# A change to a kernel

A Trainium2 kernel in raw Bass. Each change is traced through the code before it is run; then its result is given, and at the end why.

## The reference

~~~python
import numpy as np
import jax
import jax.numpy as jnp
def _softmax(x, axis=-1):
    return jax.nn.softmax(x, axis=axis)
def _gelu(x):
    return jax.nn.gelu(x, approximate=True)
def _silu(x):
    return jax.nn.silu(x)
def _sigmoid(x):
    return jax.nn.sigmoid(x)
def _layernorm(x, axis=-1, eps=1e-05):
    m = jnp.mean(x, axis=axis, keepdims=True)
    v = jnp.var(x, axis=axis, keepdims=True)
    return (x - m) / jnp.sqrt(v + eps)
def _scatter_add(tgt, idx, src, axis=0):
    return tgt.at[idx].add(src)
def _segment_sum(src, seg, n):
    return jax.ops.segment_sum(src, seg, n)
kernel_name = 'mk_adj_preln_d1_adj_r2_415518'
def setup_inputs(seed: int=0):
    np.random.seed(seed)
    _w = jnp.asarray
    def _rec_inputs():
        import jax
        import jax.numpy as jnp
        _gk = jax.random.key(seed)
        x = -0.0005207 + 1.001 * jax.random.normal(jax.random.fold_in(_gk, 1), (8192, 256), jnp.float32)
        _a = jax.random.bernoulli(jax.random.fold_in(_gk, 2), 0.000976562, (8192, 8192))
        _a = jnp.logical_or(_a, jnp.eye(8192, dtype=bool))
        _af = _a.astype(jnp.float32)
        _af = _af * jax.random.uniform(jax.random.fold_in(_gk, 3), (8192, 8192), jnp.float32, 0.05, 1)
        adj = _af
        return (x, adj)
    x, adj = _rec_inputs()
    def _L0_gnn_setup():
        import jax, jax.numpy as jnp
        import numpy as np
        N = 2048
        IN_F = 256
        OUT_F = 256
        key = jax.random.key(seed)
        k1, k2, k3, k4 = jax.random.split(key, 4)
        x = jax.random.normal(k1, (N, IN_F), dtype=jnp.float32)
        adj = jax.random.uniform(k2, (N, N), dtype=jnp.float32)
        bound = 1.0 / np.sqrt(IN_F)
        W = jax.random.uniform(k3, (OUT_F, IN_F), minval=-bound, maxval=bound, dtype=jnp.float32)
        b = jax.random.uniform(k4, (OUT_F,), minval=-bound, maxval=bound, dtype=jnp.float32)
        return {'x': x, 'adj': adj, 'W': W, 'b': b}
    _L0_gnn_all = _L0_gnn_setup()
    _L0_gnn_in = {k: v for k, v in _L0_gnn_all.items() if k in ('W', 'b')}
    del _L0_gnn_all
    return {'x': x, 'adj': adj, 'L0_gnn_W': _L0_gnn_in['W'], 'L0_gnn_b': _L0_gnn_in['b']}
def reference(x, adj, L0_gnn_W, L0_gnn_b):
    import jax
    import jax.numpy as jnp
    def _L0_gnn_ref(x, adj, W, b):
        import jax, jax.numpy as jnp
        import numpy as np
        N = 2048
        IN_F = 256
        OUT_F = 256
        adj_hat = adj + jnp.eye(adj.shape[0], dtype=adj.dtype)
        d = 1.0 / jnp.sqrt(adj_hat.sum(axis=1))
        norm_adj = d[:, None] * adj_hat * d[None, :]
        h = norm_adj @ x
        return h @ W.T + b
    h = jnp.maximum(_layernorm(x, axis=-1), 0.0)
    x = x + _L0_gnn_ref(h, adj, L0_gnn_W, L0_gnn_b)
    return x
_drawn_inputs = setup_inputs
def setup_inputs(seed=0):
    import zlib
    import numpy as np
    out = dict(_drawn_inputs(seed))
    spreads = {}
    factors = {}
    for name, (base, spread) in spreads.items():
        noise = np.random.default_rng([zlib.crc32(name.encode()), seed]).standard_normal(out[name].shape)
        drawn = base * np.exp(spread * noise) if base else spread * noise
        out[name] = jnp.asarray(drawn.astype(out[name].dtype))
    for name, factor in factors.items():
        out[name] = (out[name] * factor).astype(out[name].dtype)
    return out
~~~

## The kernel

This version passes the check below. Lines that stand in the diff are not repeated here, as marked.

~~~python
from contextlib import ExitStack
import concourse.bass as bass
from concourse import mybir
P = 128
N = 8192
F = 256
R = 512
C = R // P
BLOCKS = N // R
GROUP = 4
GROUPS = BLOCKS // GROUP
BODY = 4
AHEAD = C * BODY
ROW_BODIES = BLOCKS // BODY
LN_EPS = 1e-5
# ... lines 16 to 22 stand in the diff
        self.row0 = GROUP * group
        self.bodies = sum(n for _, n in loops)
        self.t_units = sum(kind.count("T") * n for kind, n in loops)
        self.n_units = sum(kind.count("N") * n for kind, n in loops)
        self.t_first = GROUP * group if second else 0
# ... lines 28 to 44 stand in the diff
        bodies += GROUP * ph.bodies
        t += GROUP * ph.t_units
# ... lines 47 to 52 stand in the diff
    PHASES = phases()
    FIRST, SECOND = PHASES[:GROUPS], PHASES[GROUPS:]
    base_dram = nc.dram_tensor("base_dram", (BLOCKS, P, C, F), f32)
    ctx = ExitStack()
    with ctx:
        def sb(name, shape, dt=f32):
            return ctx.enter_context(nc.sbuf_tensor(name, shape, dt))
        def pb(name, shape):
            return ctx.enter_context(nc.psum_tensor(name, shape, f32))
        def sem(name):
            return ctx.enter_context(nc.semaphore(name))
        G = sb("G", [P, N // P, GW], f32r)
        raw = [sb(f"raw{s}", [P, C, R]) for s in range(BODY)]
        a_hi = sb("a_hi", [P, C, R], f32r)
        a_lo = sb("a_lo", [P, C, R], f32r)
        wt = sb("wt", [P, 2, F])
        bias_all = sb("bias_all", [P, F])
        ident = sb("ident", [P, P])
        zeros = sb("zeros", [P, P], f32r)
        minus_half = sb("minus_half", [P, C])
        x_in = sb("x_in", [P, C, F])
        x_bias = sb("x_bias", [P, C, F])
        h = sb("h", [P, C, F])
        h_t = sb("h_t", [P, 2, R])
        stats = sb("stats", [P, C, 6])
        meanvar = sb("meanvar", [P, C, 2])
        var_eps = sb("var_eps", [P, C])
        rstd = sb("rstd", [P, C])
# ... lines 81 to 96 stand in the diff
        tile_used = sem("tile_used")
        const_in = sem("const_in")
        ident0 = sem("ident0")
        const_ready = sem("const_ready")
        x_here = sem("x_here")
        x_free = sem("x_free")
        stats_ready = sem("stats_ready")
        pool_step = sem("pool_step")
        h_ready = sem("h_ready")
        tr_ready = sem("tr_ready")
        ht_ready = sem("ht_ready")
        g_ready = sem("g_ready")
        g_used = sem("g_used")
        act_sums = sem("act_sums")
# ... lines 111 to 117 stand in the diff
        base_here = sem("base_here")
        acc_free = sem("acc_free")
        scaled_ready = sem("scaled_ready")
        out_ready = sem("out_ready")
        out_stored = sem("out_stored")
        pool_gate = sem("pool_gate")
        dve_gate = sem("dve_gate")
        def gate(eng, signal):
            eng.sem_inc(signal, 1)
        block = ctx.enter_context(nc.Block())
        @block.sync
        def _(sp):
            sp.dma_start(wt[:, :, :], w_t).then_inc(const_in, 16)
            sp.dma_start(bias_all[:, :], bias[0:1, :].broadcast_to([P, F])).then_inc(const_in, 16)
            def load(ph, row, kind, body, t0, n0, i):
                t, n = t0 + i * kind.count("T"), n0 + i * kind.count("N")
                for s, what in enumerate(kind):
                    unit = BODY * body + s
# ... lines 136 to 156 stand in the diff
            pool.memset(minus_half[:, :], -0.5)
            pool.memset(zeros[:, :].bitcast(f32), 0.0)
            pool.memset(G[:, :, F:F + 2].bitcast(f32), 1.0)
            pool.wait_ge(ident0, 1)
            pool.affine_select(out=ident[:, :], in_=ident[:, :], compare_op=ALU.not_equal, fill=1.0, base=0,
# ... lines 162 to 213 stand in the diff
            def units(ph, row, kind, body, t0, n0, i):
                t = ph.t_before + ph.t_units * row + t0 + i * kind.count("T")
                n = n0 + i * kind.count("N")
                for s, what in enumerate(kind):
                    act.wait_ge(raw_in[s], 16 * (body + 1))
                    if what == "T":
                        for b in range(C):
                            act.wait_ge(tile_used, C * t + b + 1)
                            nc.scalar.copy(a_hi[:, b, :], raw[s][:, b, :]).then_inc(act_done, 1)
                        t = t + 1
                    else:
                        for c in range(C // 2):
# ... lines 226 to 264 stand in the diff
                    if what == "T":
                        for b in range(C):
                            dve.wait_ge(act_done, AHEAD + C * (BODY * body + s) + b + 1)
                            nc.vector.tensor_tensor(a_lo[:, b, :], raw[s][:, b, :], a_hi[:, b, :].bitcast(f32),
                                                    ALU.subtract).then_inc(dve_done, 1)
                    else:
                        dve.wait_ge(raw_in[s], 16 * (body + 1))
# ... lines 272 to 411 stand in the diff
    from concourse.bass_utils import run_bass_kernel_spmd
    x, adj = np.asarray(x), np.asarray(adj)
    W, b = np.asarray(L0_gnn_W), np.asarray(L0_gnn_b)
    x_rows = np.ascontiguousarray(x.reshape(BLOCKS, C, P, F).transpose(0, 2, 1, 3))
    adj_t = np.ascontiguousarray(adj.reshape(BLOCKS, R, BLOCKS, C, P).transpose(0, 2, 4, 3, 1))
    adj_n = np.ascontiguousarray(adj.reshape(BLOCKS, C, P, BLOCKS, R).transpose(0, 3, 2, 1, 4))
    w_t = np.ascontiguousarray(W.T.reshape(2, P, F).transpose(1, 0, 2))
    bias = np.ascontiguousarray(b.reshape(1, F))
    given = {"x_rows": x_rows, "adj_t": adj_t, "adj_n": adj_n, "w_t": w_t, "bias": bias}
    nc = bacc.Bacc("TRN2", target_bir_lowering=False, num_devices=1)
    args = [nc.dram_tensor(name, a.shape, mybir.dt.from_np(a.dtype), kind="ExternalInput").ap()
            for name, a in given.items()]
    out = nc.dram_tensor("out_rows", x_rows.shape, mybir.dt.float32, kind="ExternalOutput").ap()
    gnn_kernel(nc, *args, out)
    r = run_bass_kernel_spmd(nc, [given], core_ids=[0])
    got = r.results[0]["out_rows"]
    return np.ascontiguousarray(got.transpose(0, 2, 1, 3).reshape(N, F))
~~~

## The check

Each version is built for the chip and then run in the instruction-level simulator with its race detector on. The run must end, and the outputs must be finite and agree with the reference within bounds. A version can fail by a data race, a semaphore race, a deadlock, NaN or inf, wrong values, a read of memory that it has not written, or a refusal by the build. The simulator fills memory that was never written with NaN and refuses most reads of bytes that still belong to an earlier tile.

## Change 1, to the kernel above

~~~diff
--- before.py
+++ after.py
@@ -16,7 +16,8 @@
 GW = 2 * F + 2
 SUMMED = F + 2
 SUM4, MIX4, MUL4 = "NNNN", "TNTN", "TTTT"
-PASS1_LOOPS = [[(SUM4, 2), (SUM4, 2)], [(MIX4, 2), (SUM4, 2)], [(MIX4, 2), (MIX4, 2)], [(MIX4, 2), (MUL4, 2)]]
+PASS1_LOOPS = [[(SUM4, 2), (SUM4, 2)], [(MIX4, 1), (MIX4, 1), (SUM4, 2)],
+               [(MIX4, 2), (MIX4, 2)], [(MIX4, 2), (MUL4, 2)]]
 class Phase:
     def __init__(self, second, group, loops, bodies_before, t_before, rows_before, acc_before):
         self.second, self.group, self.loops = second, group, loops
@@ -28,17 +29,20 @@
         self.n_first = GROUP * group
         self.bodies_before, self.t_before = bodies_before, t_before
         self.rows_before, self.acc_before = rows_before, acc_before
-    def parts(self):
-        body = t = n = 0
-        for kind, count in self.loops:
-            yield kind, count, body, t, n
-            body += count
-            t += count * kind.count("T")
-            n += count * kind.count("N")
+    def loop(self, k, row):
+        found = []
+        for j in (range(1) if k == 0 else range(1, len(self.loops))):
+            before = self.loops[:j]
+            found.append((*self.loops[j], self.bodies_before + self.bodies * row + sum(n for _, n in before),
+                          sum(n * what.count("T") for what, n in before),
+                          sum(n * what.count("N") for what, n in before)))
+        return found
+    def at(self, row):
+        return self.row0 + row
 def phases():
     found, bodies, t, rows, acc = [], 0, 0, 0, 0
     plans = [(False, g, PASS1_LOOPS[g]) for g in range(GROUPS)]
-    plans += [(True, g, [(MUL4, GROUPS - g)]) for g in range(GROUPS)]
+    plans += [(True, g, [(MUL4, 1), (MUL4, GROUPS - g - 1)][:GROUPS - g]) for g in range(GROUPS)]
     for second, g, loops in plans:
         ph = Phase(second, g, loops, bodies, t, rows, acc)
         found.append(ph)
@@ -47,6 +51,11 @@
         rows += GROUP
         acc += GROUP if ph.t_units else 0
     return found
+def each_row(eng, plan, step):
+    for ph, behind in zip(plan, [*plan[1:], None]):
+        with eng.Fori(0, GROUP - 1) as row:
+            step(ph, row, ph, row + 1)
+        step(ph, GROUP - 1, behind, 0)
 def gnn_kernel(nc, x_rows, adj_t, adj_n, w_t, bias, out_rows):
     f32, f32r = mybir.dt.float32, mybir.dt.float32r
     ALU, ACT, AX = mybir.AluOpType, mybir.ActivationFunctionType, mybir.AxisListType.X
@@ -81,16 +90,16 @@
         newton = sb("newton", [P, C])
         sums = sb("sums", [P, C, BLOCKS])
         total = sb("total", [P, C])
-        total2 = sb("total2", [P, C])
+        d_row = sb("d_row", [P, C])
         d_all = sb("d_all", [P, N // P])
         part = sb("part", [P, C, SUMMED])
         g_all = sb("g_all", [P, C, F])
         base_in = x_in
         scaled = h
         result = g_all
-        acc = pb("acc", [P, C, 512])
-        tr_ps = pb("tr_ps", [P, 2, 512])
-        g_ps = pb("g_ps", [P, 2, 512])
+        acc = pb("acc", [P, 2 * C, 512])
+        tr_ps = acc[:, C:C + 2, :]
+        g_ps = acc[:, C + 2:C + 4, :]
         raw_in = [sem(f"raw_in{s}") for s in range(BODY)]
         act_done = sem("act_done")
         dve_done = sem("dve_done")
@@ -111,7 +120,8 @@
         sums_free = sem("sums_free")
         total_ready = sem("total_ready")
         d_ready = sem("d_ready")
-        dve_step = sem("dve_step")
+        stats_step = sem("stats_step")
+        g_added = sem("g_added")
         G_ready = sem("G_ready")
         base_ready = sem("base_ready")
         base_stored = sem("base_stored")
@@ -136,21 +146,22 @@
                     sp.wait_ge(act_done, C * unit + C)
                     sp.wait_ge(dve_done, C * unit + C)
                     if what == "T":
-                        src = adj_t[bass.ds(ph.row0 + row, 1), bass.ds(ph.t_first + t, 1), :, :, :]
+                        src = adj_t[bass.ds(ph.at(row), 1), bass.ds(ph.t_first + t, 1), :, :, :]
                         t = t + 1
                     else:
-                        src = adj_n[bass.ds(ph.row0 + row, 1), bass.ds(ph.n_first + n, 1), :, :, :]
+                        src = adj_n[bass.ds(ph.at(row), 1), bass.ds(ph.n_first + n, 1), :, :, :]
                         n = n + 1
                     sp.dma_start(raw[s][:, :, :], src.rearrange("a b p c j -> (a b p) c j")).then_inc(raw_in[s], 16)
             for ph in PHASES:
                 with sp.Fori(0, GROUP) as row:
                     if not ph.second:
-                        sp.wait_ge(x_free, ph.rows_before + row + 1)
-                        sp.dma_start(x_in[:, :, :], x_rows[bass.ds(ph.row0 + row, 1), :, :, :].rearrange(
+                        sp.wait_ge(x_free, ph.at(row) + 1)
+                        sp.dma_start(x_in[:, :, :], x_rows[bass.ds(ph.at(row), 1), :, :, :].rearrange(
                             "a p c f -> (a p) c f")).then_inc(x_here, 16)
-                    for kind, count, body0, t0, n0 in ph.parts():
-                        with sp.Fori(0, count) as i:
-                            load(ph, row, kind, ph.bodies_before + ph.bodies * row + body0 + i, t0, n0, i)
+                    for k in range(2):
+                        for kind, count, body, t0, n0 in ph.loop(k, row):
+                            with sp.Fori(0, count) as i:
+                                load(ph, row, kind, body + i, t0, n0, i)
         @block.gpsimd
         def _(pool):
             pool.memset(ident[:, :], 0.0).then_inc(ident0, 1)
@@ -162,52 +173,68 @@
                                pattern=[[-1, P]], channel_multiplier=1).then_inc(const_ready, 1)
             pool.wait_ge(const_ready, 1)
             pool.wait_ge(const_in, 32)
-            STEPS = 10
+            NORM_STEPS, ROW_STEPS = 6, 10
             def rsqrt(step, out, v):
                 step(pool.tensor_tensor(out, v, minus_half[:, :], ALU.pow))
                 step(pool.tensor_tensor(newton[:, :], out, out, ALU.mult))
                 step(pool.tensor_tensor(newton[:, :], newton[:, :], v, ALU.mult))
                 step(pool.tensor_scalar(newton[:, :], newton[:, :], -0.5, 1.5, ALU.mult, ALU.add))
                 return pool.tensor_tensor(out, out, newton[:, :], ALU.mult)
-            for ph in FIRST:
-                with pool.Fori(0, GROUP) as row:
-                    done = [0]
-                    at = ph.rows_before + row
-                    def step(ins):
-                        done[0] += 1
-                        ins.then_inc(pool_step, 1)
-                        pool.wait_ge(pool_step, at * STEPS + done[0])
-                        gate(pool, pool_gate)
-                    pool.wait_ge(stats_ready, at + 1)
+            bias_c = bias_all[:, :].rearrange("p (a f) -> p a f", a=1).broadcast_to([P, C, F])
+            def normalise(at, step, first_one=False):
+                pool.wait_ge(stats_ready, at + 1)
+                gate(pool, pool_gate)
+                step(pool.tensor_scalar(var_eps[:, :], meanvar[:, :, 1], LN_EPS, None, ALU.add))
+                step(rsqrt(step, rstd[:, :], var_eps[:, :]))
+                if not first_one:
+                    pool.wait_ge(tr_ready, at)
                     gate(pool, pool_gate)
-                    step(pool.tensor_scalar(var_eps[:, :], meanvar[:, :, 1], LN_EPS, None, ALU.add))
-                    step(rsqrt(step, rstd[:, :], var_eps[:, :]))
-                    for c in range(C):
-                        last = pool.tensor_scalar(h[:, c, :], x_in[:, c, :], meanvar[:, c, 0:1], rstd[:, c:c + 1],
-                                                  ALU.subtract, ALU.mult)
-                    last.then_inc(h_ready, 1)
-                    bias_c = bias_all[:, :].rearrange("p (a f) -> p a f", a=1).broadcast_to([P, C, F])
-                    pool.tensor_tensor(x_bias[:, :, :], x_in[:, :, :], bias_c, ALU.add).then_inc(x_free, 1)
-                    pool.wait_ge(total_ready, at + 1)
-                    rsqrt(step, total2[:, :], total[:, :]).then_inc(d_ready, 1)
-                    assert done[0] == STEPS
-                    pool.wait_ge(base_ready, at + 1)
+                for c in range(C):
+                    last = pool.tensor_scalar(h[:, c, :], x_in[:, c, :], meanvar[:, c, 0:1], rstd[:, c:c + 1],
+                                              ALU.subtract, ALU.mult)
+                last.then_inc(h_ready, 1)
+            def add_bias():
+                pool.tensor_tensor(x_bias[:, :, :], x_in[:, :, :], bias_c, ALU.add).then_inc(x_free, 1)
+            def first(ph, row, behind, row_behind):
+                done = [0]
+                at = ph.at(row)
+                def step(ins):
+                    done[0] += 1
+                    ins.then_inc(pool_step, 1)
+                    pool.wait_ge(pool_step, NORM_STEPS + at * ROW_STEPS + done[0])
                     gate(pool, pool_gate)
-                    pool.dma_start(base_dram[bass.ds(at, 1), :, :, :].rearrange("a p c f -> (a p) c f"),
-                                   x_bias[:, :, :]).then_inc(base_stored, 16)
-                    pool.wait_ge(base_stored, 16 * at + 16)
-            for ph in SECOND:
-                with pool.Fori(0, GROUP) as row:
-                    at = ph.row0 + row
-                    pool.wait_ge(out_ready, at + 1)
-                    gate(pool, pool_gate)
-                    pool.dma_start(base_in[:, :, :], base_dram[bass.ds(at, 1), :, :, :].rearrange(
-                        "a p c f -> (a p) c f")).then_inc(base_here, 16)
-                    pool.wait_ge(out_ready, at + 2)
-                    gate(pool, pool_gate)
-                    pool.dma_start(out_rows[bass.ds(at, 1), :, :, :].rearrange("a p c f -> (a p) c f"),
-                                   result[:, :, :]).then_inc(out_stored, 16)
-                    pool.wait_ge(out_stored, 16 * at + 16)
+                pool.wait_ge(total_ready, at + 1)
+                rsqrt(step, d_row[:, :], total[:, :]).then_inc(d_ready, 1)
+                if not behind.second:
+                    normalise(behind.at(row_behind), step)
+                pool.wait_ge(base_ready, at + 1)
+                gate(pool, pool_gate)
+                pool.dma_start(base_dram[bass.ds(at, 1), :, :, :].rearrange("a p c f -> (a p) c f"),
+                               x_bias[:, :, :]).then_inc(base_stored, 16)
+                pool.wait_ge(base_stored, 16 * at + 16)
+                if not behind.second:
+                    add_bias()
+                    assert done[0] == ROW_STEPS
+            def second(ph, row, behind, row_behind):
+                at = ph.at(row)
+                pool.wait_ge(out_ready, at + 1)
+                gate(pool, pool_gate)
+                pool.dma_start(base_in[:, :, :], base_dram[bass.ds(at, 1), :, :, :].rearrange(
+                    "a p c f -> (a p) c f")).then_inc(base_here, 16)
+                pool.wait_ge(out_ready, at + 2)
+                gate(pool, pool_gate)
+                pool.dma_start(out_rows[bass.ds(at, 1), :, :, :].rearrange("a p c f -> (a p) c f"),
+                               result[:, :, :]).then_inc(out_stored, 16)
+                pool.wait_ge(out_stored, 16 * at + 16)
+            at_start = [0]
+            def start_step(ins):
+                at_start[0] += 1
+                ins.then_inc(pool_step, 1)
+                pool.wait_ge(pool_step, at_start[0])
+            normalise(0, start_step, True)
+            add_bias()
+            assert at_start[0] == NORM_STEPS
+            each_row(pool, PHASES, lambda ph, *rest: (second if ph.second else first)(ph, *rest))
         @block.scalar
         def _(act):
             act.sem_inc(act_done, AHEAD)
@@ -226,39 +253,35 @@
                             nc.scalar.activation(raw[s][:, c, :], raw[s][:, c, :], ACT.Copy,
                                                  accum_out=sums[:, c, bass.ds(n, 1)]).then_inc(act_done, 2)
                         n = n + 1
-            for ph in FIRST:
-                with act.Fori(0, GROUP) as row:
-                    at = ph.rows_before + row
-                    for k, (kind, count, body0, t0, n0) in enumerate(ph.parts()):
-                        if n0 == 0 and "N" in kind:
-                            act.wait_ge(sums_free, at + 1)
-                        with act.Fori(0, count) as i:
-                            units(ph, row, kind, ph.bodies_before + ph.bodies * row + body0 + i, t0, n0, i)
-                        if k == 0:
-                            act.wait_ge(tr_ready, at + 1)
-                            nc.scalar.activation(h_t[:, 0, :], tr_ps[:, 0, :], ACT.Relu)
-                            nc.scalar.activation(h_t[:, 1, :], tr_ps[:, 1, :], ACT.Relu).then_inc(ht_ready, 1)
-            for ph in SECOND:
-                with act.Fori(0, GROUP) as row:
-                    at = ph.row0 + row
-                    for kind, count, body0, t0, n0 in ph.parts():
-                        with act.Fori(0, count) as i:
-                            units(ph, row, kind, ph.bodies_before + ph.bodies * row + body0 + i, t0, n0, i)
+            def loops(ph, row, k):
+                for kind, count, body, t0, n0 in ph.loop(k, row):
+                    if k == 0 and not ph.second:
+                        act.wait_ge(sums_free, ph.at(row) + 1)
+                    with act.Fori(0, count) as i:
+                        units(ph, row, kind, body + i, t0, n0, i)
+            def step(ph, row, behind, row_behind):
+                at = ph.at(row)
+                loops(ph, row, 1)
+                if not ph.second:
+                    act.wait_ge(tr_ready, at + 1)
+                    nc.scalar.activation(h_t[:, 0, :], tr_ps[:, 0, :], ACT.Relu)
+                    nc.scalar.activation(h_t[:, 1, :], tr_ps[:, 1, :], ACT.Relu).then_inc(ht_ready, 1)
+                if behind:
+                    loops(behind, row_behind, 0)
+                if ph.second:
                     act.wait_ge(tile_used, C * (ph.t_before + ph.t_units * (row + 1)) + C)
                     act.wait_ge(out_ready, at + 1)
                     for c in range(C):
-                        nc.scalar.activation(scaled[:, c, :], acc[:, c, F:2 * F], ACT.Copy,
+                        nc.scalar.activation(scaled[:, c, :], acc[:, bass.ds(C * (row % 2) + c, 1), F:2 * F], ACT.Copy,
                                              scale=d_all[:, bass.ds(C * at + c, 1)]).then_inc(scaled_ready, 1)
+            loops(PHASES[0], 0, 0)
+            each_row(act, PHASES, step)
         @block.vector
         def _(dve):
             dve.sem_inc(dve_done, AHEAD)
             dve.sem_inc(acc_free, C)
             for buffer_free in (x_free, g_used, sums_free, out_ready):
                 dve.sem_inc(buffer_free, 1)
-            def steps(ph):
-                return 3 if ph.t_units else 2
-            def steps_before(ph):
-                return GROUP * sum(steps(p) for p in FIRST[:ph.group])
             def units(ph, row, kind, body, t0, n0, i):
                 n = n0 + i * kind.count("N")
                 for s, what in enumerate(kind):
@@ -272,140 +295,146 @@
                         nc.vector.tensor_reduce(sums[:, C // 2:C, bass.ds(n, 1)], raw[s][:, C // 2:C, :], AX,
                                                 ALU.add).then_inc(dve_done, C)
                         n = n + 1
-            for ph in FIRST:
-                with dve.Fori(0, GROUP) as row:
-                    done = [0]
-                    at = ph.rows_before + row
-                    def step(ins):
-                        done[0] += 1
-                        ins.then_inc(dve_step, 1)
-                        dve.wait_ge(dve_step, steps_before(ph) + row * steps(ph) + done[0])
-                    dve.wait_ge(x_here, 16 * at + 16)
+            def loops(ph, row, k):
+                for kind, count, body, t0, n0 in ph.loop(k, row):
+                    with dve.Fori(0, count) as i:
+                        units(ph, row, kind, body + i, t0, n0, i)
+            def statistics(at):
+                dve.wait_ge(x_here, 16 * at + 16)
+                for c in range(C):
+                    last = nc.vector.bn_stats(stats[:, c, :], x_in[:, c, :])
+                last.then_inc(stats_step, 1)
+                dve.wait_ge(stats_step, at + 1)
+                gate(dve, dve_gate)
+                for c in range(C):
+                    last = nc.vector.bn_aggr(meanvar[:, c, :], stats[:, c, :])
+                last.then_inc(stats_ready, 1)
+            def row_sums(ph, row):
+                row_done = AHEAD + C * BODY * (ph.bodies_before + ph.bodies * (row + 1))
+                dve.wait_ge(act_done, row_done)
+                dve.wait_ge(dve_done, row_done)
+                nc.vector.tensor_reduce(total[:, :], sums[:, :, 0:ph.n_units], AX, ALU.add).then_inc(sums_free, 1)
+                dve.wait_ge(sums_free, ph.at(row) + 2)
+                if ph.t_units:
+                    dve.wait_ge(tile_used, C * (ph.t_before + ph.t_units * (row + 1)) + C)
                     for c in range(C):
-                        last = nc.vector.bn_stats(stats[:, c, :], x_in[:, c, :])
-                    step(last)
-                    gate(dve, dve_gate)
-                    for c in range(C):
-                        last = nc.vector.bn_aggr(meanvar[:, c, :], stats[:, c, :])
-                    last.then_inc(stats_ready, 1)
-                    for kind, count, body0, t0, n0 in ph.parts():
-                        with dve.Fori(0, count) as i:
-                            units(ph, row, kind, ph.bodies_before + ph.bodies * row + body0 + i, t0, n0, i)
-                    row_done = AHEAD + C * BODY * (ph.bodies_before + ph.bodies * (row + 1))
-                    dve.wait_ge(act_done, row_done)
-                    dve.wait_ge(dve_done, row_done)
-                    nc.vector.tensor_reduce(total[:, :], sums[:, :, 0:ph.n_units], AX, ALU.add).then_inc(sums_free, 1)
-                    dve.wait_ge(sums_free, at + 2)
-                    if ph.t_units:
-                        dve.wait_ge(tile_used, C * (ph.t_before + ph.t_units * (row + 1)) + C)
-                        for c in range(C):
-                            nc.vector.tensor_copy(part[:, c, :], acc[:, c, 0:SUMMED]).then_inc(acc_free, 1)
-                        dve.wait_ge(acc_free, C * (ph.acc_before + row + 2))
-                        nc.vector.scalar_tensor_tensor(out=total[:, :], in0=part[:, :, F], scalar=1.0,
-                                                       in1=total[:, :], op0=ALU.add, op1=ALU.add).then_inc(total_ready, 1)
-                    else:
-                        nc.vector.tensor_scalar(total[:, :], total[:, :], 1.0, None, ALU.add).then_inc(total_ready, 1)
-                    dve.wait_ge(d_ready, at + 1)
-                    step(nc.vector.tensor_copy(d_all[:, bass.ds(C * at, C)], total2[:, :]))
-                    dve.wait_ge(g_ready, at + 1)
-                    for c in range(C):
-                        g_c = g_ps[:, c // 2, F * (c % 2):F * (c % 2) + F]
-                        nc.vector.tensor_scalar(g_all[:, c, :], g_c, total2[:, c:c + 1], None, ALU.mult)
-                        last = nc.vector.tensor_scalar(G[:, bass.ds(C * at + c, 1), 0:F], g_c, total2[:, c:c + 1], None, ALU.mult)
-                    last.then_inc(g_used, 1)
-                    dve.wait_ge(g_used, at + 2)
-                    nc.vector.tensor_tensor(G[:, bass.ds(C * at, C), F + 2:GW], g_all[:, :, :],
-                                            G[:, bass.ds(C * at, C), 0:F].bitcast(f32), ALU.subtract).then_inc(G_ready, 1)
-                    if ph.t_units:
-                        step(nc.vector.tensor_tensor(g_all[:, :, :], g_all[:, :, :], part[:, :, 0:F], ALU.add))
-                    dve.wait_ge(x_free, at + 2)
-                    for c in range(C):
-                        last = nc.vector.scalar_tensor_tensor(out=x_bias[:, c, :], in0=g_all[:, c, :],
-                                                              scalar=total2[:, c:c + 1], in1=x_bias[:, c, :],
-                                                              op0=ALU.mult, op1=ALU.add)
-                    last.then_inc(base_ready, 1)
-                    assert done[0] == steps(ph)
-            for ph in SECOND:
-                with dve.Fori(0, GROUP) as row:
-                    at = ph.row0 + row
-                    for kind, count, body0, t0, n0 in ph.parts():
-                        with dve.Fori(0, count) as i:
-                            units(ph, row, kind, ph.bodies_before + ph.bodies * row + body0 + i, t0, n0, i)
-                    dve.wait_ge(base_here, 16 * at + 16)
-                    for c in range(C):
-                        dve.wait_ge(scaled_ready, C * at + c + 1)
-                        nc.vector.scalar_tensor_tensor(out=scaled[:, c, :], in0=acc[:, c, 0:F],
-                                                       scalar=d_all[:, bass.ds(C * at + c, 1)], in1=scaled[:, c, :],
-                                                       op0=ALU.mult, op1=ALU.add).then_inc(acc_free, 1)
+                        nc.vector.tensor_copy(part[:, c, :], acc[:, c, 0:SUMMED]).then_inc(acc_free, 1)
                     dve.wait_ge(acc_free, C * (ph.acc_before + row + 2))
-                    nc.vector.tensor_tensor(result[:, :, :], scaled[:, :, :], base_in[:, :, :],
-                                            ALU.add).then_inc(out_ready, 1)
+                    nc.vector.scalar_tensor_tensor(out=total[:, :], in0=part[:, :, F], scalar=1.0, in1=total[:, :],
+                                                   op0=ALU.add, op1=ALU.add).then_inc(total_ready, 1)
+                else:
+                    nc.vector.tensor_scalar(total[:, :], total[:, :], 1.0, None, ALU.add).then_inc(total_ready, 1)
+            def finish_first(ph, row):
+                at = ph.at(row)
+                dve.wait_ge(d_ready, at + 1)
+                nc.vector.tensor_copy(d_all[:, bass.ds(C * at, C)], d_row[:, :])
+                dve.wait_ge(g_ready, at + 1)
+                for c in range(C):
+                    g_c = g_ps[:, c // 2, F * (c % 2):F * (c % 2) + F]
+                    nc.vector.tensor_scalar(g_all[:, c, :], g_c, d_row[:, c:c + 1], None, ALU.mult)
+                    last = nc.vector.tensor_scalar(G[:, bass.ds(C * at + c, 1), 0:F], g_c, d_row[:, c:c + 1], None, ALU.mult)
+                last.then_inc(g_used, 1)
+                dve.wait_ge(g_used, at + 2)
+                nc.vector.tensor_tensor(G[:, bass.ds(C * at, C), F + 2:GW], g_all[:, :, :],
+                                        G[:, bass.ds(C * at, C), 0:F].bitcast(f32), ALU.subtract).then_inc(G_ready, 1)
+                if ph.t_units:
+                    nc.vector.tensor_tensor(g_all[:, :, :], g_all[:, :, :], part[:, :, 0:F], ALU.add).then_inc(g_added, 1)
+                    dve.wait_ge(g_added, ph.acc_before + row + 1)
+                dve.wait_ge(x_free, at + 2)
+                for c in range(C):
+                    last = nc.vector.scalar_tensor_tensor(out=x_bias[:, c, :], in0=g_all[:, c, :],
+                                                          scalar=d_row[:, c:c + 1], in1=x_bias[:, c, :],
+                                                          op0=ALU.mult, op1=ALU.add)
+                last.then_inc(base_ready, 1)
+            def finish_second(ph, row):
+                at = ph.at(row)
+                dve.wait_ge(base_here, 16 * at + 16)
+                for c in range(C):
+                    dve.wait_ge(scaled_ready, C * at + c + 1)
+                    nc.vector.scalar_tensor_tensor(out=scaled[:, c, :], in0=acc[:, bass.ds(C * (row % 2) + c, 1), 0:F],
+                                                   scalar=d_all[:, bass.ds(C * at + c, 1)], in1=scaled[:, c, :],
+                                                   op0=ALU.mult, op1=ALU.add).then_inc(acc_free, 1)
+                dve.wait_ge(acc_free, C * (ph.acc_before + row + 2))
+                nc.vector.tensor_tensor(result[:, :, :], scaled[:, :, :], base_in[:, :, :],
+                                        ALU.add).then_inc(out_ready, 1)
+            def step(ph, row, behind, row_behind):
+                loops(ph, row, 1)
+                if not ph.second:
+                    row_sums(ph, row)
+                    if not behind.second:
+                        statistics(behind.at(row_behind))
+                if behind:
+                    loops(behind, row_behind, 0)
+                (finish_second if ph.second else finish_first)(ph, row)
+            statistics(0)
+            loops(PHASES[0], 0, 0)
+            each_row(dve, PHASES, step)
         @block.tensor
         def _(pe):
             pe.sem_inc(tile_used, C)
             pe.wait_ge(const_ready, 1)
             pe.wait_ge(const_in, 32)
-            def products(ph, kind, body, t0, i):
-                t = t0 + i * kind.count("T")
+            def mm(out, stationary, moving, start=False):
+                return nc.tensor.matmul(out, stationary, moving, start=start, stop=False, skip_group_check=True)
+            def open_banks(bank, freed):
+                for c in range(C):
+                    pe.wait_ge(acc_free, freed + c + 1)
+                    mm(acc[:, bank + c, 0:2], zeros[:, :], zeros[:, 0:2], start=True)
+            def products(ph, kind, bank, body, t):
                 for s in [s for s, what in enumerate(kind) if what == "T"]:
                     for b in range(C):
-                        k = C * (ph.t_first + t) + b
+                        Gb = G[:, bass.ds(C * (ph.t_first + t) + b, 1), :]
                         pe.wait_ge(dve_done, AHEAD + C * (BODY * body + s) + b + 1)
                         for c in range(C):
-                            hi = a_hi[:, b, P * c:P * c + P]
-                            lo = a_lo[:, b, P * c:P * c + P]
+                            hi, lo = a_hi[:, b, P * c:P * c + P], a_lo[:, b, P * c:P * c + P]
                             if ph.second:
-                                Gk = G[:, bass.ds(k, 1), :]
-                                pe_mm(acc[:, c, 0:F], hi, Gk[:, :, 0:F])
-                                pe_mm(acc[:, c, F:2 * F], hi, Gk[:, :, F + 2:GW])
-                                last = pe_mm(acc[:, c, 0:F], lo, Gk[:, :, 0:F])
+                                mm(acc[:, bank + c, 0:F], hi, Gb[:, :, 0:F])
+                                mm(acc[:, bank + c, F:2 * F], hi, Gb[:, :, F + 2:GW])
+                                last = mm(acc[:, bank + c, 0:F], lo, Gb[:, :, 0:F])
                             else:
-                                Gk = G[:, bass.ds(k, 1), :]
-                                pe_mm(acc[:, c, 0:SUMMED], hi, Gk[:, :, 0:SUMMED])
-                                pe_mm(acc[:, c, 0:F], hi, Gk[:, :, F + 2:GW])
-                                last = pe_mm(acc[:, c, 0:SUMMED], lo, Gk[:, :, 0:SUMMED])
+                                mm(acc[:, c, 0:SUMMED], hi, Gb[:, :, 0:SUMMED])
+                                mm(acc[:, c, 0:F], hi, Gb[:, :, F + 2:GW])
+                                last = mm(acc[:, c, 0:SUMMED], lo, Gb[:, :, 0:SUMMED])
                         last.then_inc(tile_used, 1)
                     t = t + 1
-                return last
-            def pe_mm(out, stationary, moving, start=False):
-                return nc.tensor.matmul(out, stationary, moving, start=start, stop=False, skip_group_check=True)
-            def open_banks(count):
-                for c in range(C):
-                    pe.wait_ge(acc_free, count + c + 1)
-                    pe_mm(acc[:, c, 0:2], zeros[:, :], zeros[:, 0:2], start=True)
+            def loops(ph, row, k, bank):
+                for kind, count, body, t0, n0 in ph.loop(k, row):
+                    if "T" in kind:
+                        with pe.Fori(0, count) as i:
+                            products(ph, kind, bank, body + i, t0 + i * kind.count("T"))
             for ph in FIRST:
+                if ph.group:
+                    pe.wait_ge(G_ready, GROUP * ph.group - 1)
                 with pe.Fori(0, GROUP) as row:
-                    at = ph.rows_before + row
+                    at = ph.at(row)
+                    if ph.t_units:
+                        open_banks(0, C * (ph.acc_before + row))
+                    loops(ph, row, 0, 0)
                     pe.wait_ge(h_ready, at + 1)
                     for k in range(2):
                         for c in range(C):
                             last = nc.tensor.transpose(tr_ps[:, k, P * c:P * c + P], h[:, c, P * k:P * k + P], ident[:, :])
                     last.then_inc(tr_ready, 1)
-                    if ph.t_units:
-                        open_banks(C * (ph.acc_before + row))
-                        if ph.group:
-                            pe.wait_ge(G_ready, GROUP * ph.group)
-                    parts = list(ph.parts())
-                    for j, (kind, count, body0, t0, n0) in enumerate(parts):
-                        if "T" in kind:
-                            with pe.Fori(0, count) as i:
-                                products(ph, kind, ph.bodies_before + ph.bodies * row + body0 + i, t0, i)
-                        if j == 0:
-                            pe.wait_ge(ht_ready, at + 1)
-                            pe.wait_ge(g_used, at + 1)
-                            for c in range(C):
-                                for k in range(2):
-                                    last = nc.tensor.matmul(g_ps[:, c // 2, F * (c % 2):F * (c % 2) + F],
-                                                            h_t[:, k, P * c:P * c + P], wt[:, k, :],
-                                                            start=(k == 0), stop=(k == 1))
-                            last.then_inc(g_ready, 1)
-            pe.wait_ge(G_ready, BLOCKS)
+                    if ph.group:
+                        pe.wait_ge(G_ready, GROUP * ph.group)
+                    loops(ph, row, 1, 0)
+                    pe.wait_ge(ht_ready, at + 1)
+                    pe.wait_ge(g_used, at + 1)
+                    for c in range(C):
+                        for k in range(2):
+                            last = nc.tensor.matmul(g_ps[:, c // 2, F * (c % 2):F * (c % 2) + F],
+                                                    h_t[:, k, P * c:P * c + P], wt[:, k, :],
+                                                    start=(k == 0), stop=(k == 1))
+                    last.then_inc(g_ready, 1)
+            pe.wait_ge(acc_free, C * (SECOND[0].acc_before + 1))
             for ph in SECOND:
-                with pe.Fori(0, GROUP) as row:
-                    open_banks(C * (ph.acc_before + row))
-                    for kind, count, body0, t0, n0 in ph.parts():
-                        with pe.Fori(0, count) as i:
-                            products(ph, kind, ph.bodies_before + ph.bodies * row + body0 + i, t0, i)
+                with pe.Fori(0, GROUP // 2) as pair:
+                    for side in range(2):
+                        row = 2 * pair + side
+                        open_banks(C * side, C * (ph.acc_before + row - 1))
+                        loops(ph, row, 0, C * side)
+                        pe.wait_ge(G_ready, BLOCKS)
+                        loops(ph, row, 1, C * side)
 def kernel(x, adj, L0_gnn_W, L0_gnn_b):
     import numpy as np
     import concourse.bacc as bacc
~~~

### Trace

1. The diff, hunk by hunk.
- `PASS1_LOOPS`: group 1 becomes `(MIX4,1),(MIX4,1),(SUM4,2)`.
- `Phase.loop(k,row)` replaces `parts`; `at(row)` is added; pass-2 plans split off a one-body first loop.
- `each_row` runs rows 0..2 in a loop and row 3 in Python, handing over the row behind.
- `total2` becomes `d_row`; `acc` grows to 8 banks, with `tr_ps` as banks 4-5 and `g_ps` as banks 6-7.
- `dve_step` is replaced by `stats_step` and `g_added`.
- SP: body indices and `x_free` index only.
- Pool: normalise for the next row moves ahead of the base store; `pool_step` has a new count.
- ACT and DVE: loop 0 of the next row runs before the current row is finished; pass 2 reads bank `C * (row % 2) + c`.
- PE: loop 0 precedes the transposes, the G product follows loop 1, and pass 2 alternates bank halves.

2. Do the unit counts still cover the matrix? Group 1 has bodies 1+1+2=4, T=2+2=4, N=2+2+8=12, as before. Its second MIX4 gets t0=2, n0=2, and SUM4 gets n0=4, ending at column 11. Pass-2 group g has 1+(3-g) bodies from `t_first`=4g; group 3 slices to a single loop, so `loop(1,row)` is empty. Counts agree, and PSUM stays at 4+2+2=8 banks.

3. Does PE read a G block too early? `pe.wait_ge(G_ready, GROUP * ph.group - 1)` gives 3, 7, 11. Loop 0 T blocks are 0-1 in group 1, and 0-3 in groups 2 and 3: all ready. Then `GROUP * ph.group` precedes loop 1. Pass-2 loop 0 uses blocks 0-3 on group 0, before `pe.wait_ge(G_ready, BLOCKS)`; the later groups come after that wait. Closed.

4. Can the row 3 to row 4 handover lock? DVE at row 3: loop 1, `row_sums(3)`, `statistics(4)`, loop 0 of row 4, `finish_first(3)`. Statistics needs x_here=80; SP loads it once x_free>=5, and 1 plus add_bias(0..3) is 5, the last issued by Pool in `first` of row 2 after base_ready 3, which `finish_first(2)` gave. Loop 0 of row 4 needs a_hi from ACT, which reaches it after row 3's Relu, and PE, which reaches it after row 3's g matmuls. PE's wait for G_ready 3 was met by row 2. `finish_first(3)` then gives G_ready 4, on which PE waits only after loop 0 and the transposes. h_ready 5 comes from normalise(4), before Pool waits on base_ready 4. No cycle. Row 15 goes the same way: acc_free 52 is reached in `row_sums(15)`, ahead of DVE's pass-2 loop 0, and G_ready 16 is wanted only after PE's loop 0.

5. Pool counts: startup makes 1+4+1=6 steps; each row 4+6=10. The waits are 6+10*at+done, and row 15 makes only its four with the assertion skipped. x_bias: `add_bias` follows the `base_stored` wait. h: `pool.wait_ge(tr_ready, at)` holds until the earlier row's transposes end. newton: d_row's final multiply reads it, and normalise passes a completion wait on later Pool work on the same partitions before rewriting it.

6. Can `statistics(at+1)` overwrite meanvar while normalise(at) reads it? It waits for x_here of at+1, whose load waited x_free>=at+2, incremented by add_bias(at), after normalise(at). Closed. d_row is rewritten by Pool only after base_ready of the previous row, after DVE's last d_row read. total is rewritten in the next `row_sums`, after `finish_first` waited d_ready. part is read in `finish_first(at)` by the instruction that increments `g_added`, and DVE waits for that before `row_sums(at+1)`.

7. sums: ACT's loop 0 of the next row waits `sums_free` >= at+1 for that row; initial 1 plus one per reduce fits, and DVE's own writes follow its reduce and the `sums_free` wait.

8. The removed step after `nc.vector.tensor_copy(d_all...)`: is d_all read before it lands? A following DVE instruction signals g_used, DVE waits g_used at+2, then signals G_ready; the Trainium skill's VectorE page makes the next op start only after the pipe empties, and its PSUM page calls the VectorE queue strict FIFO. ACT reads d_all only after tile_used for tiles PE issued after G_ready 16. The true read-after-write, g_all plus part, keeps `g_added`: acc_before+row+1, first 1, last 12.

9. Pass-2 banks. Finished rows m give acc_free=4+4m. Row 0: acc_before 12, the extra wait is 52, so all twelve accumulating first rows are evacuated. Row 1 opens banks 4-7 with waits 49..52. Is anyone still reading tr_ps or g_ps? PE passed ht_ready 16 and, in row 0, G_ready 16, which DVE signals after its g_used wait. Row 2 opens bank 0 at 53: row 0's bank 0 freed. Row 15 opens at 4*(24+3-1)+1=105, i.e. row 13's bank 4. Parity carries over groups, since each has four rows. On the Trainium skill's PSUM page first_mm clears the whole bank of bits in the written quadrants; the zeros matmul covers 128 partitions, so old transpose data is overwritten. ACT reads bank c before scaled_ready and DVE reads it after, so no two engines meet in one bank.

10. Pass-2 drain: ACT waits for row tiles after loop 0 of the next row; PE can run that loop because it needs only the row two earlier freed. DVE does the same loop, then waits base_here and scaled_ready. out_ready runs 1, 2, ... and Pool stores result before the next base load, so result and base_in cannot be overrun. x_in's reuse as base_in follows base_ready 16.

11. Operands: in `acc[:, bass.ds(C * (row % 2) + c, 1), 0:F]` a unit middle dimension stands beside a 2-D operand, as in the existing G writes, and one PSUM input is used per VectorE op. Whether the builder lowers `%` on a loop index is not shown; nothing printed opposes it. `tr_ps` and `g_ps` are sliced views of in-bounds banks.

12. No fault remains. The riskiest new access is PE opening banks 4-7 for pass-2 row 1, closed by `pe.wait_ge(G_ready, BLOCKS)` in row 0 after the `ht_ready` wait. The forecast is a pass, with the modulo index as residual doubt.

Verdict before the run: it passes the check (chance of passing: 83 in 100).

### Result

The version passed the check.

## Why change 1 passed

A near version failed with a data race:

~~~text
RaceCondition: Single-core race (core 0)
WRITE(h) without proper synchronization with prior op READ(h) which is PE instruction #1, but this WRITE is only synchronized with PE instructions through #0.
Prior Instruction I-8017 :  PE Matmult wait:S[h_ready]>=R[PE_tmp_8014] out=[dt.float32@acc_set+2048:[[4096, 128], [1, 128]]] in=[dt.float32@ident_set:[[128, 128], [1, 128]], dt.float32@h_set:[[1024, 128], [1, 128]]] start_tensor_calc=True stop_tensor_calc=True is_transpose=True tile_size=(128, 128) tile_position=(0, 0) 
[cut]
~~~

From that version to this one (the hunks that bear on the fault; 5 others are left out):

~~~diff
--- before.py
+++ after.py
@@ -178,9 +182,12 @@
                 return pool.tensor_tensor(out, out, newton[:, :], ALU.mult)
             bias_c = bias_all[:, :].rearrange("p (a f) -> p a f", a=1).broadcast_to([P, C, F])
-            def normalise(at, step):
+            def normalise(at, step, first_one=False):
                 pool.wait_ge(stats_ready, at + 1)
                 gate(pool, pool_gate)
                 step(pool.tensor_scalar(var_eps[:, :], meanvar[:, :, 1], LN_EPS, None, ALU.add))
                 step(rsqrt(step, rstd[:, :], var_eps[:, :]))
+                if not first_one:
+                    pool.wait_ge(tr_ready, at)
+                    gate(pool, pool_gate)
                 for c in range(C):
                     last = pool.tensor_scalar(h[:, c, :], x_in[:, c, :], meanvar[:, c, 0:1], rstd[:, c:c + 1],
@@ -225,5 +232,5 @@
                 ins.then_inc(pool_step, 1)
                 pool.wait_ge(pool_step, at_start[0])
-            normalise(0, start_step)
+            normalise(0, start_step, True)
             add_bias()
             assert at_start[0] == NORM_STEPS
~~~

The easiest place to break is the reuse of `h`. `first` now calls `normalise(behind.at(row_behind), step)` right after `total_ready`, so Pool overwrites `h` for the next row before the current row's `base_ready`. In the old kernel the next write of `h` followed `base_ready`, which followed `g_ready` and hence the transposes. That protection is gone: in group 0 `row_sums` needs only ACT and DVE sums, so `total_ready` says nothing about PE's transposes of the current row.

The new line `pool.wait_ge(tr_ready, at)` replaces it. For row 1 it needs 1, incremented by row 0's last transpose; for row 15 it needs 15. Row 0 has no earlier reader, hence `first_one=True`.

The near version lacks that wait. Its message names a WRITE of `h` not ordered after a PE transpose reading `h_set`; the writer is cut off, but is likely `normalise`'s `tensor_scalar`. The rule, from the message, is that a write must be ordered after the prior read. The wait makes no cycle: the transposes of row at-1 need an `h_ready` that Pool has already given.

On a chip. No chip run of this version is shown, and a pass in the simulator leaves that open.

The trace in hindsight. The forecast was right. Step 5 decided it: `pool.wait_ge(tr_ready, at)` "holds until the earlier row's transposes end", exactly the order that the near version lacks. Step 12 ranked the pass-2 bank opening as riskier, though; the near run failed on `h`.

Step 8 is false where the VectorE page "makes the next op start only after the pipe empties": that page says a next op that is not held starts earlier, and that the drain is no data-visibility fence. `d_all` rests instead on semaphore waits: DVE waits for `g_used`, incremented by a later DVE instruction than the copy, and ACT's read follows through `G_ready` and `tile_used`.

The other counts recompute: 6 and 10 Pool steps, 80, 52, 53, 105. The result settles step 11's modulo doubt for the build and the simulator.

To carry over. When a software-pipelining change moves a buffer's next write ahead of the wait that used to follow its readers, list every reader of that buffer and find a semaphore, incremented by that reader or, if the reader is a compute instruction, by a later compute instruction of its engine, that the moved write waits for, directly or through other engines' waits, at the right count.
